# A change to a kernel

A Trainium2 kernel in raw Bass for eight cores. Each change is traced through the code before it is run; then its result is given, and at the end why.

## The inputs

From the reference program:

~~~python
kernel_name = 'mk_prb_d1_jaxref_1024_aeea22'
def setup_inputs(seed: int = 0):
    np.random.seed(seed)
    _w = jnp.asarray
    def _L0_attn_setup():
        import jax, jax.numpy as jnp
        import numpy as np
        NUM_HEADS = 16
        ENCODER_DIM = 1024
        HEAD_DIM = ENCODER_DIM // NUM_HEADS
        BATCH, SEQ_LEN = (2, 2048)
        def alibi_slopes(num_heads):
            x = (2.0 ** 8) ** (1.0 / num_heads)
            return jnp.asarray([1.0 / x ** (i + 1) for i in range(num_heads)], dtype=jnp.float32)
        key = jax.random.key(seed)
        ks = jax.random.split(key, 9)
        d = ENCODER_DIM
        s = 0.02
        return {'inputs': jax.random.normal(ks[0], (BATCH, SEQ_LEN, d), dtype=jnp.float32), 'Wq': jax.random.normal(ks[1], (d, d), dtype=jnp.float32) * s, 'bq': jax.random.normal(ks[2], (d,), dtype=jnp.float32) * s, 'Wk': jax.random.normal(ks[3], (d, d), dtype=jnp.float32) * s, 'bk': jax.random.normal(ks[4], (d,), dtype=jnp.float32) * s, 'Wv': jax.random.normal(ks[5], (d, d), dtype=jnp.float32) * s, 'bv': jax.random.normal(ks[6], (d,), dtype=jnp.float32) * s, 'Wo': jax.random.normal(ks[7], (d, d), dtype=jnp.float32) * s, 'bo': jax.random.normal(ks[8], (d,), dtype=jnp.float32) * s}
    _L0_attn_in = _L0_attn_setup()
    def _L0_ffn_setup():
        import jax, jax.numpy as jnp
        import numpy as np
        D_IN, D_HID = (1024, 4096)
        def _ternary(key, shape):
            return jax.random.randint(key, shape, -1, 2).astype(jnp.float32)
        def _tlin(x, w, s):
            return jnp.einsum('bsi,oi->bso', x, w) * s
        key = jax.random.key(seed)
        ks = jax.random.split(key, 12)
        inv = lambda fan: 1.0 / np.sqrt(fan).astype(np.float32)
        return {'x': jax.random.normal(ks[0], (4, 2048, D_IN), dtype=jnp.float32), 'w1_w': _ternary(ks[1], (D_HID, D_IN)), 'w1_s': jax.random.uniform(ks[2], (D_HID,), dtype=jnp.float32) * inv(D_IN), 'w2_w': _ternary(ks[3], (D_HID, D_IN)), 'w2_s': jax.random.uniform(ks[4], (D_HID,), dtype=jnp.float32) * inv(D_IN), 'h1_w': _ternary(ks[5], (D_HID, D_HID)), 'h1_s': jax.random.uniform(ks[6], (D_HID,), dtype=jnp.float32) * inv(D_HID), 'h2_w': _ternary(ks[7], (D_HID, D_HID)), 'h2_s': jax.random.uniform(ks[8], (D_HID,), dtype=jnp.float32) * inv(D_HID), 'w3_w': _ternary(ks[9], (D_IN, D_HID)), 'w3_s': jax.random.uniform(ks[10], (D_IN,), dtype=jnp.float32) * inv(D_HID)}
    _L0_ffn_in = _L0_ffn_setup()
    _d = {
        "L0_attn_inputs": _L0_attn_in["inputs"],
        "L0_attn_Wq": _L0_attn_in["Wq"],
        "L0_attn_bq": _L0_attn_in["bq"],
        "L0_attn_Wk": _L0_attn_in["Wk"],
        "L0_attn_bk": _L0_attn_in["bk"],
        "L0_attn_Wv": _L0_attn_in["Wv"],
        "L0_attn_bv": _L0_attn_in["bv"],
        "L0_attn_Wo": _L0_attn_in["Wo"],
        "L0_attn_bo": _L0_attn_in["bo"],
        "L0_ffn_w1_w": _L0_ffn_in["w1_w"],
        "L0_ffn_w1_s": _L0_ffn_in["w1_s"],
        "L0_ffn_w2_w": _L0_ffn_in["w2_w"],
        "L0_ffn_w2_s": _L0_ffn_in["w2_s"],
        "L0_ffn_h1_w": _L0_ffn_in["h1_w"],
        "L0_ffn_h1_s": _L0_ffn_in["h1_s"],
        "L0_ffn_h2_w": _L0_ffn_in["h2_w"],
        "L0_ffn_h2_s": _L0_ffn_in["h2_s"],
        "L0_ffn_w3_w": _L0_ffn_in["w3_w"],
        "L0_ffn_w3_s": _L0_ffn_in["w3_s"],
    }
    _x0 = _d["L0_attn_inputs"]
    _d["L0_attn_inputs"] = jax.random.normal(jax.random.fold_in(jax.random.key(seed), 1), (4, 4096, 1024), dtype=_x0.dtype)
    del _x0
    return _d
~~~

## The kernel

This version passes the check below. Parts that the changes do not touch are left out, as marked.

~~~python
import math
from contextlib import ExitStack
import numpy as np
import concourse.bass as bass
import concourse.mybir as mybir
from concourse.bass_utils import run_bass_kernel_spmd
F32 = mybir.dt.float32
BF16 = mybir.dt.bfloat16
AF = mybir.ActivationFunctionType
ALU = mybir.AluOpType
B, S, E, H, D = 4, 4096, 1024, 16, 64
DH, QC, NKT = 4096, 2048, 32
THRESH = 64.0
EPS = 1e-5
_xb = (2.0 ** 8) ** (1.0 / H)
SLOPES32 = [float(np.float32(1.0 / _xb ** (i + 1))) for i in range(H)]
def _kt0(h):
    lo = 3968.0 - THRESH / SLOPES32[h]
    return 0 if lo <= 0 else min(NKT - 1, int(math.ceil(lo / 128.0)))
KT0 = [_kt0(h) for h in range(H)]
NP = H // 2
PK0 = [min(KT0[2 * P], KT0[2 * P + 1]) for P in range(NP)]
P0 = [min(P for P in range(NP) if PK0[P] <= kt) for kt in range(NKT)]
KOFF = [sum(NKT - PK0[p] for p in range(P)) * 128 for P in range(NP)]
NPT = sum(NKT - k for k in PK0)
VOFF = [sum(NP - P0[k] for k in range(kt)) * 192 for kt in range(NKT)]
PAIR_ORDER = [7, 0, 6, 1, 5, 2, 4, 3]
BASE = 16512
XN_AT, V_AT, K_AT, Q_AT, TAB_AT = 0, 65536, 116224, 150016, 182784
DYN_AT = TAB_AT + 3840
HN = [342, 342, 340]
TOK = [0, 684, 1368]
A_SZ = 16 * 342 * 2
P0_AT = 65792
P1_AT = P0_AT + 4 * A_SZ
C_AT = P1_AT + 4 * A_SZ
SLOT_OF = [i % 7 if i < 14 else (i - 14) % 3 for i in range(NKT)]
SLOT_NEXT = [next((j for j in range(i + 1, NKT) if SLOT_OF[j] == SLOT_OF[i]), None) for i in range(NKT)]
SLOT_USE = [sum(SLOT_OF[j] == SLOT_OF[i] for j in range(i + 1)) for i in range(NKT)]
def v_units(kt, hf):
    pa = max(P0[kt], 4 * hf)
    return [("V", kt, pa, 4 * hf + 4)] if pa < 4 * hf + 4 else []
def k_units(c, hf):
    return [("K", P, c, 0) for P in range(4 * hf + 3, 4 * hf - 1, -1) if PK0[P] < 4 * c + 4]
def tile_units(kt):
    u = v_units(kt, 1) + v_units(kt, 0)
    return u + k_units(kt // 4, 1) + k_units(kt // 4, 0) if kt % 4 == 0 else u
AFTER = [[] for _ in range(NKT)]
# ... lines 49 to 55 left out
UNITS = [u for a in AFTER for u in a]
UNIT0 = [sum(len(a) for a in AFTER[:i]) for i in range(NKT)]
NU = len(UNITS)
V_DONE = {kt: max(n for n, u in enumerate(UNITS) if u[0] == "V" and u[1] == kt) + 1 for kt in range(NKT)}
BATCHES = [[(qc, P, k) for k in range(kt, min(kt + 2, NKT))]
           for qc in range(4) for P in PAIR_ORDER for kt in range(PK0[P], NKT, 2)]
NB = len(BATCHES)
def sides(P, kt):
    return [s for s in (0, 1) if kt >= KT0[2 * P + s]]
N0 = {}
_n = 0
for _b in BATCHES:
    for _ev in _b:
        N0[_ev] = _n
        _n += len(sides(_ev[1], _ev[2]))
NS = _n
GROUP = {(qc, P): qc * NP + k for qc in range(4) for k, P in enumerate(PAIR_ORDER)}
G_END = {GROUP[qc, P]: N0[qc, P, NKT - 1] + len(sides(P, NKT - 1)) for qc in range(4) for P in range(NP)}
G_OF = {GROUP[k]: k for k in GROUP}
def attention_order():
    steps, fill = {}, []
    pend, done = [], 0
    ffn = [(k, u) for u in range(128) for k in ("w1", "w2")]
    todo, count, urgent = 0, {}, []
    for b in range(NB + 1):
        items = BATCHES[b - 1] if b else []
        for i in range(3):
            if i == 1 and urgent:
                pass
            if i < len(items):
                qc, P, kt = items[i]
                at = steps.setdefault((b, i), [])
                if kt == NKT - 1:
                    while len(pend) >= 2:
                        at.append(pend[0].pop(0))
                        if not pend[0]:
                            pend.pop(0)
                            done += 1
                            if done % NP == 0:
                                count[done // NP - 1] = 6
                    at.append(("end", GROUP[qc, P]))
                    pend.append([(s, GROUP[qc, P]) for s in range(8)])
                if pend:
                    at.append(pend[0].pop(0))
                    if not pend[0]:
                        pend.pop(0)
                        done += 1
                        if done % NP == 0:
                            count[done // NP - 1] = 6
                for q in list(count):
                    count[q] -= 1
                    if count[q] == 0:
                        del count[q]
                        urgent += [("wo", 8 * q + fo) for fo in range(8)]
        if b < NB:
            if urgent:
                fill.append(urgent.pop(0))
            else:
                fill.append(ffn[todo])
                todo += 1
    rest = [s for g in pend for s in g]
    fill += ffn[todo:] + urgent + [("wo", 24 + fo) for fo in range(8)]
    return steps, rest, fill
STEPS, STEPS_LEFT, FILL = attention_order()
NF = len(FILL)
FIDX = {t: f for f, t in enumerate(FILL)}
F_BANKS = [[6, 7][f % 2] if f < NB else [6, 7, 0, 1, 2, 5][(f - NB) % 6] for f in range(NF)]
F_LAST = {bk: max(f for f in range(NF) if F_BANKS[f] == bk) for bk in (0, 1, 2, 5, 6, 7)}
F_PREV = [max([g for g in range(f) if F_BANKS[g] == F_BANKS[f]], default=None) for f in range(NF)]
def store_pieces(tc):
    got = []
    for p in range(3):
        a, b = max(tc * 512, TOK[p]), min(tc * 512 + 512, TOK[p] + 2 * HN[p])
        if a < b:
            got.append((p, a, b))
    return got
def u_of(u):
    return u // 2, 2 * (u // 64) + u % 2
HO_CNT = [sum(len(store_pieces(u_of(v)[1])) for v in range(u % 3, u + 1, 3)) for u in range(128)]
HO_END = [[HO_CNT[max(v for v in range(64 * T + 64) if v % 3 == k)] for k in range(3)] for T in range(2)]
def ac_of(w):
    return w % 2 if w < 24 else w - 24
AC_CNT = [sum(ac_of(v) == ac_of(w) for v in range(w + 1)) for w in range(32)]
USES, USE_OF = [], {}
_c = ["C0", "C1", "C2"]
for _p in range(3):
    for _s, _ring, _m in ((0, _c + ["E0", "E1"], 32), (1, [_c[2], _c[0], _c[1], "F0"], 32),
                          (2, [_c[2], _c[0], _c[1], "G0", "G1"], 8)):
        for _k in range(_m):
# ... lines 145 to 147 left out
USE_K = {USE_OF[k]: k for k in USE_OF}
USE_CNT = [sum(USES[v][3] == USES[u][3] for v in range(u + 1)) for u in range(len(USES))]
USE_PREV = [max([v for v in range(u) if USES[v][3] == USES[u][3]], default=None) for u in range(len(USES))]
PRODUCTS = ["h11", "h21", "t4", "t2", "t3", "t1", "h22"]
C11, U2, U3, C21, U4, C22, C12 = range(7)
FREES = [None, C11, C21, U2, U3, C22, C12]
SUM_OF = {3: 2, 4: 3, 5: 1, 6: 4}
def build_nc():
    nc = bass.Bass("TRN2", target_bir_lowering=False)
    es = ExitStack()
    xk = nc.dram_tensor("xk", [NKT, 128, E], F32, kind="ExternalInput").ap()
    xT = nc.dram_tensor("xT", [8, 128, QC], F32, kind="ExternalInput").ap()
    WD = {n: nc.dram_tensor(n, [E, E], F32, kind="ExternalInput").ap() for n in ("Wq", "Wk", "Wv", "Wo")}
    cvec = nc.dram_tensor("cvec", [128, 200], F32, kind="ExternalInput").ap()
    w12 = nc.dram_tensor("w12", [32, 128, 2, 8, 128], F32, kind="ExternalInput").ap()
    h1sl = nc.dram_tensor("h1sl", [32, 128, 32, 128], F32, kind="ExternalInput").ap()
    h2sl = nc.dram_tensor("h2sl", [32, 128, 32, 128], F32, kind="ExternalInput").ap()
    w3sl = nc.dram_tensor("w3sl", [8, 128, 32, 128], F32, kind="ExternalInput").ap()
    out = nc.dram_tensor("out", [8, 128, QC], F32, kind="ExternalOutput").ap()
    h_d = nc.dram_tensor("h_d", [3, 128, 32, 684], BF16, kind="Internal").ap()
    w3_d = nc.dram_tensor("w3_d", [8, 128, 32, 128], BF16, kind="Internal").ap()
    acc_d = nc.dram_tensor("acc_d", [8, 128, QC], F32, kind="Internal").ap()
    nc.alloc_sbuf_tensor("arena", [128, 106368], BF16)
    def sb(name, shape, dt, at):
        return nc.alloc_sbuf_tensor_at(name, shape, dt, offset=BASE + at).ap()
    XN = sb("XN", [128, 2, 2, 8, 1024], BF16, XN_AT)
    V = sb("V", [128, NPT * 192], BF16, V_AT)
    K = sb("K", [128, NPT * 128], BF16, K_AT)
    Q = sb("Q", [128, 4, 8, 512], BF16, Q_AT)
    Wk = sb("Wk", [128, 8, 1024], BF16, Q_AT)
    Wv = sb("Wv", [128, 8, 1024], BF16, Q_AT + 16384)
    cv = sb("cv", [128, 200], F32, TAB_AT)
    p2 = sb("p2", [128, 512], F32, TAB_AT + 800)
    ws = sb("ws", [128, 64], F32, TAB_AT + 2848)
    idb = sb("idb", [128, 128], BF16, TAB_AT + 3104)
    st = sb("st", [128, 4, 16], F32, TAB_AT + 3360)
    eps = sb("eps", [128, 1], F32, TAB_AT + 3616)
    xin = [sb(f"xin{i}", [128, 1024], F32, DYN_AT + 4096 * i if i < 3 else V_AT + 2304 + 4096 * (i - 3))
           for i in range(7)]
    xnb = [sb(f"xnb{i}", [128, 1024], BF16, DYN_AT + 12288 + 2048 * i if i < 2 else V_AT) for i in range(3)]
    idf = sb("idf", [128, 128], F32, DYN_AT + 24576)
    XV = [sb(f"XV{i}", [128, 8, 128], BF16, DYN_AT + 16384 + 2048 * i) for i in range(4)]
    Wq = sb("Wq", [128, 8, 1024], BF16, 49152)
    eT = [sb(f"eT{i}", [128, 512], BF16, DYN_AT + 1024 * i if i < 6 else 47104 + 1024 * (i - 6)) for i in range(8)]
    CA = [sb(f"CA{i}", [128, 512], F32, DYN_AT + 6144 + 4096 * i) for i in range(2)]
    CB = [sb(f"CB{i}", [128, 512], F32, DYN_AT + 8192 + 4096 * i) for i in range(2)]
    DN = sb("DN", [128, 512], F32, 45056)
    TH = [sb(f"TH{i}", [128, 512], F32, DYN_AT + 14336 + 2048 * i) for i in range(2)]
    HO = [sb(f"HO{i}", [128, 512], BF16, DYN_AT + 18432 + 1024 * i) for i in range(3)]
    AC = [sb(f"AC{i}", [128, 512], F32, DYN_AT + 21504 + 2048 * i if i < 2 else 32768 + 2048 * (i - 2))
# ... lines 198 to 200 left out
    A = {k: sb("A" + k, [128, 16, 342], BF16, A_SZ * i if i < 6 else DYN_AT + 11008)
         for i, k in enumerate(("h11", "h21", "h22", "t1", "t2", "t3", "t4"))}
    HP = sb("HP", [128, 32, 684], BF16, P0_AT)
    HQ = sb("HQ", [128, 32, 684], BF16, P1_AT)
    SLOT = {n: sb("W" + n, [128, 32, 128], BF16, at) for n, at in (
        ("C0", C_AT), ("C1", C_AT + 8192), ("C2", C_AT + 16384), ("E0", 131072), ("E1", 139264),
        ("F0", P0_AT), ("G0", 0), ("G1", 8192))}
    BS = [sb(f"BS{i}", [128, 16, 128], BF16, at) for i, at in enumerate(
        [DYN_AT + 11008 + A_SZ, C_AT + 24576] + [P0_AT + 8192 + 4096 * i for i in range(6)])]
    G = [[sb(f"G{k}{i}", [128, 2, 342], F32, DYN_AT + 2752 * (2 * k + i)) for i in range(2)] for k in range(2)]
    TF = [[sb(f"TF{k}{i}", [128, 342], F32, P1_AT + 1376 * (2 * k + i)) for i in range(2)] for k in range(2)]
    R = {k: sb("R" + k, [128, 342], F32, DYN_AT + 1376 * i)
         for i, k in enumerate(("p1", "u2", "u3", "c11", "c12", "c21", "c22"))}
    UO = [sb(f"UO{i}", [128, 2, 342], F32, 16384 + 5504 * i) for i in range(3)]
    XO = [sb(f"XO{i}", [128, 2, 342], F32, 16384 + 5504 * i + 2752) for i in range(3)]
    PS2 = [nc.alloc_psum_tensor(f"PS{i}", [128, 1024], F32).ap() for i in range(4)]
    BK = [PS2[i // 2][:, (i % 2) * 512:(i % 2 + 1) * 512] for i in range(8)]
    def sem(n):
        return es.enter_context(nc.semaphore(n))
# ... lines 220 to 235 left out
    s_tr, s_ev, s_xv, s_u, s_ue = sem("s_tr"), sem("s_ev"), sem("s_xv"), sem("s_u"), sem("s_ue")
    s_tab, s_ones = sem("s_tab"), sem("s_ones")
    s_q, s_qa, s_qd = sem("s_q"), sem("s_qa"), sem("s_qd")
    s_qk, s_exp, s_av, s_ca, s_cb = sem("s_qk"), sem("s_exp"), sem("s_av"), sem("s_ca"), sem("s_cb")
    s_dn, s_rd, s_nm, s_ctx = sem("s_dn"), sem("s_rd"), sem("s_nm"), sem("s_ctx")
# ... lines 241 to 244 left out
    one2 = float(np.frombuffer(np.uint32(0x3F803F80).tobytes(), np.float32)[0])
    ones = V.bitcast(F32).rearrange("p (t c) -> p t c", c=96)[:, :, 32:64]
    def own(d, qc):
        return XN[:, 0, qc // 2, d, (qc % 2) * 512:(qc % 2 + 1) * 512]
    def xn_at(kt):
        c0 = (kt % 16) * 64
        return XN[:, :, kt // 16, :, c0:c0 + 64]
    def halves(pp, n):
        return PS2[pp].rearrange("p (h c) -> p h c", h=2)[:, :, 0:n]
    def unit_bank(n):
        return 3 + n % 5
    def q_evict_count(m, par):
        return sum(PAIR_ORDER[v % 8] % 2 == par for v in range(m + 1))
    Q_LAST = {unit_bank(NU + m): m for m in range(27, 32)}
    def quarters(p, j):
        r1, r2 = [SLOT[USES[USE_OF[p, 1, 2 * j + i]][3]] for i in range(2)]
        return r1[:, 0:16, :], r1[:, 16:32, :], r2[:, 0:16, :], r2[:, 16:32, :]
    def arrived(e, u):
        e.wait_ge(l_use[USES[u][3]], 16 * USE_CNT[u])
    def tensor_program(e):
# ... lines 265 to 295 left out
        def q_evicted(m):
            if PAIR_ORDER[m % 8] % 2 == 0:
                e.wait_ge(s_qa, q_evict_count(m, 0))
            else:
                e.wait_ge(s_qd, q_evict_count(m, 1))
# ... lines 301 to 311 left out
        def fill(f, lo, hi):
            kind, k = FILL[f]
            bank = BK[F_BANKS[f]]
            if lo == 0:
                if F_PREV[f] is not None:
                    e.wait_ge(s_fd, F_PREV[f] + 1)
                elif F_BANKS[f] > 5:
                    q_evicted(Q_LAST[F_BANKS[f]])
                if kind == "w1" and k % 2 == 0:
                    e.wait_ge(l_w12[k // 2 % 3], 16 * (k // 6 + 1))
                if kind == "wo" and k % 8 == 0:
                    e.wait_ge(l_wo, 16)
                    e.wait_ge(s_ctx, k + 8)
            for i in range(lo, hi):
                if kind == "wo":
                    qc, fo = k // 8, k % 8
                    t = e.matmul(bank, Wo[:, i, fo * 128:(fo + 1) * 128], Q[:, qc, i, :], start=(i == 0), stop=(i == 7))
                else:
                    j, tc = u_of(k)
                    t = e.matmul(bank, W12[j % 3][:, 0 if kind == "w1" else 1, i, :], own(i, tc),
                                 start=(i == 0), stop=(i == 7))
            if hi == 8:
                t.then_inc(s_f, 1)
        def scores(qc, P, kt):
# ... lines 336 to 339 left out
            if n >= 4:
                e.wait_ge(s_exp, n + len(sides(P, kt)) - 4)
            elif n == 2:
                q_evicted(Q_LAST[5])
            for k, s in enumerate(sides(P, kt)):
                e.matmul(BK[[0, 1, 2, 5][(n + k) % 4]], K[64 * s:64 * s + 64, ko:ko + 128],
                         Q[64 * s:64 * s + 64, qc, P, :], start=True, stop=True,
                         tile_position=(64 * s, 0)).then_inc(s_qk, 1)
        def values(qc, P, kt):
            n, g = N0[qc, P, kt], GROUP[qc, P]
            for k, s in enumerate(sides(P, kt)):
                first = kt == KT0[2 * P + s]
                e.wait_ge(s_exp, n + k + 1)
                if first and g:
                    e.wait_ge((s_ca, s_cb)[s], g)
                elif first:
                    q_evicted(Q_LAST[3 + s])
                vo = VOFF[kt] + (P - P0[kt]) * 192 + 64 * s
                e.matmul(BK[3 + s], V[:, vo:vo + 128], eT[(n + k) % 8][:, :], start=first,
                         stop=(kt == NKT - 1)).then_inc(s_av, 1)
        e.wait_ge(s_ones, 4)
        e.wait_ge(s_ue, NU)
        for b in range(NB + 1):
            prev = BATCHES[b - 1] if b else []
# ... lines 364 to 373 left out
            if b < NB:
                fill(b, 6, 8)
        e.wait_ge(s_exp, NS)
        for f in range(NB, NF):
            fill(f, 0, 8)
        for p in range(3):
            n = HN[p]
            for k in range(32):
                u, pp = USE_OF[p, 0, k], k % 4
                W = SLOT[USES[u][3]]
# ... lines 384 to 401 left out
            def bank_of(j, r):
                return BK[(7 * j + r) % 8]
            def bank_empty(j, r):
                q = 7 * j + r
                if q < 8:
                    e.wait_ge(s_g1, 32 * p + 29 + q // 2)
                elif (q - 8) % 7 == 0:
                    e.wait_ge(s_p1, 16 * p + (q - 8) // 7 + 1)
                else:
                    e.wait_ge(s_cm, 112 * p + (q - 8) // 7 * 7 + FREES[(q - 8) % 7] + 1)
            def product(j, r, W, lo, hi):
                for c in range(lo, hi):
                    m = e.matmul(bank_of(j, r)[:, 0:n], W[:, c, :], A[PRODUCTS[r]][:, c, 0:n],
                                 start=(c == 0), stop=(c == 15))
                if hi == 16:
                    m.then_inc(s_pr, 1)
# ... lines 418 to 441 left out
            for i in range(8):
                u, pp = USE_OF[p, 2, i], i % 4
                W = SLOT[USES[u][3]]
# ... lines 445 to 461 left out
    def scalar_program(e):
        def deviation(i):
            s = st[:, i % 4, :]
            e.wait_ge(s_ag, i + 1)
            e.activation(s[:, 14:15], s[:, 13:14], AF.Sqrt, bias=eps[:, 0:1], scale=1.0).then_inc(s_sd, 1)
# ... lines 467 to 469 left out
        for i in range(NKT):
            if i + 3 < NKT:
                deviation(i + 3)
            e.wait_ge(s_tr, i + 1)
            e.copy(xn_at(31 - i).rearrange("p h d r -> p d h r"),
                   BK[i % 2].bitcast(BF16).rearrange("p (d h r) -> p d h r", h=2, r=64)).then_inc(s_ev, 1)
            for n, (kind, a, b, c) in enumerate(AFTER[i], UNIT0[i]):
                bank = BK[unit_bank(n)]
                e.wait_ge(s_u, n + 1)
                if kind == "V":
                    kt, pa, m = a, b, c - b
                    vo = VOFF[kt] + (pa - P0[kt]) * 192
                    e.copy(V[:, vo:vo + m * 192].rearrange("p (m s r) -> p m s r", s=3, r=64)[:, :, 0:3:2, :],
                           bank[:, 0:m * 128].rearrange("p (m s r) -> p m s r", s=2, r=64)).then_inc(s_ue, 1)
                else:
# ... lines 485 to 487 left out
                    e.activation(K[:, ko:ko + w].rearrange("p (t h r) -> p h t r", h=2, r=64),
                                 bank[:, 0:w].rearrange("p (h t r) -> p h t r", h=2, r=64), AF.Identity,
                                 bias=cv[:, P:P + 1], scale=1.0).then_inc(s_ue, 1)
        e.wait_ge(s_u, NU)
        for m in range(32):
# ... lines 493 to 497 left out
        def gate(f):
            kind, k = FILL[f]
            if kind == "w1":
                j, tc = u_of(k)
                e.wait_ge(s_f, f + 1)
                if k >= 2:
                    e.wait_ge(s_fd, FIDX["w2", k - 2] + 1)
                e.activation(TH[k % 2][:, :], BK[F_BANKS[f]], AF.Tanh, bias=0.0,
                             scale=ws[:, j % 32:j % 32 + 1]).then_inc(s_th, 1)
        e.wait_ge(s_q, 32)
        e.wait_ge(s_tab, 1)
        for b in range(NB + 1):
            if b < NB:
                for qc, P, kt in BATCHES[b]:
                    n = N0[qc, P, kt]
                    for k, s in enumerate(sides(P, kt)):
                        h = 2 * P + s
                        e.wait_ge(s_qk, n + k + 1)
                        e.activation(eT[(n + k) % 8][:, :], BK[[0, 1, 2, 5][(n + k) % 4]], AF.Exp,
                                     bias=p2[:, h * 32 + kt:h * 32 + kt + 1], scale=0.125).then_inc(s_exp, 1)
            for i in range(2):
                for step, g in STEPS.get((b, i), ()):
                    if step == "end":
                        e.wait_ge(s_av, G_END[g])
                        if g >= 2:
                            e.wait_ge(s_ctx, g - 1)
                        e.copy(CA[g % 2][:, :], BK[3]).then_inc(s_ca, 1)
            if b < NB:
                gate(b)
        for f in range(NB, NF - 8):
            gate(f)
        for fo in range(8):
            e.wait_ge(s_fd, NF - 7 + fo)
            e.dma_start(acc_d[fo][:, 1536:2048], AC[fo][:, :]).then_inc(l_ac[fo], 16)
        def load_sum(p, i):
            q, n, t0 = (8 * p + i) % 3, HN[p], TOK[p]
            e.wait_ge(l_out[q], 16 * ((8 * p + i) // 3))
            e.dma_start(UO[q][:, :, 0:n], acc_d[i][:, t0:t0 + 2 * n].rearrange("p (h c) -> p h c", h=2)).then_inc(l_acc[q], 16)
            e.dma_start(XO[q][:, :, 0:n], xT[i][:, t0:t0 + 2 * n].rearrange("p (h c) -> p h c", h=2)).then_inc(l_xo[q], 16)
        def attention_stored(qc):
            for a in range(8):
                if qc == 3 or a < 2:
                    e.wait_ge(l_ac[a], 16 * max(AC_CNT[w] for w in range(8 * qc + 8) if ac_of(w) == a))
# ... lines 541 to 571 left out
            def gelu2(j, r, name, hf, t):
                e.wait_ge(s_cm, 112 * p + 7 * j + r + 1)
                c0 = 112 + j + 16 * hf
                e.activation(HQ[:, j + 16 * hf, t * n:(t + 1) * n], R[name][:, 0:n], AF.Gelu, bias=0.0,
                             scale=cv[:, c0:c0 + 1]).then_inc(s_g2, 1)
# ... lines 577 to 600 left out
    def vector_program(e):
        def statistics(i):
            s, x = st[:, i % 4, :], xin[SLOT_OF[i]]
            e.wait_ge(l_x[SLOT_OF[i]], 16 * SLOT_USE[i])
            if i >= 4:
                e.wait_ge(s_ap, i - 3)
            e.bn_stats(s[:, 0:6], x[:, 0:512])
            e.bn_stats(s[:, 6:12], x[:, 512:1024]).then_inc(s_bn, 1)
            e.wait_ge(s_bn, i + 1)
            e.bn_aggr(s[:, 12:14], s[:, 0:12]).then_inc(s_ag, 1)
        def normalise(i):
            s = st[:, i % 4, :]
            e.wait_ge(s_sd, i + 1)
            e.reciprocal(s[:, 15:16], s[:, 14:15]).then_inc(s_rc, 1)
            e.wait_ge(s_rc, i + 1)
            if i >= 3:
                e.wait_ge(s_tr, i - 2)
            e.tensor_scalar(xnb[i % 3][:, :], xin[SLOT_OF[i]][:, :], s[:, 12:13], s[:, 15:16],
                            ALU.subtract, ALU.mult).then_inc(s_ap, 1)
        def ones_at(k0, k1):
            return ones[:, VOFF[k0] // 192:VOFF[k1] // 192, :]
# ... lines 622 to 627 left out
        for i in range(NKT):
# ... lines 629 to 632 left out
            if i == 14:
                e.memset(ones_at(2, 16), one2).then_inc(s_ones, 1)
            if i == 1:
                e.memset(ones[:, VOFF[16] // 192:, :], one2).then_inc(s_ones, 1)
                e.wait_ge(l_cv, 16)
                for h in range(H):
                    e.tensor_scalar(p2[:, h * 32:(h + 1) * 32], cv[:, 168:200], -4095.0, SLOPES32[h],
                                    ALU.add, ALU.mult)
                e.tensor_scalar(ws[:, 0:32], cv[:, 16:48], 0.5, None, ALU.mult).then_inc(s_ones, 1)
                e.wait_ge(s_ones, 2)
                e.tensor_tensor(ws[:, 32:64], ws[:, 0:32], cv[:, 48:80], ALU.mult).then_inc(s_tab, 1)
        e.wait_ge(s_tr, 30)
        e.memset(ones_at(0, 2), one2).then_inc(s_ones, 1)
        e.wait_ge(s_u, NU)
        for m in range(32):
            qc, P = m // 8, PAIR_ORDER[m % 8]
            if P % 2 == 1:
                e.wait_ge(s_q, m + 1)
                e.tensor_scalar(Q[:, qc, P, :], BK[unit_bank(NU + m)], cv[:, 8 + P:9 + P], None,
                                ALU.add).then_inc(s_qd, 1)
        def norm_step(step, g):
            qc, P = G_OF[g]
            ca, cb = CA[g % 2], CB[g % 2]
            if step == 0:
                e.wait_ge(s_ca, g + 1)
                if g:
                    e.wait_ge(s_ctx, g)
                e.tensor_copy(DN[0:64, :], ca[64:128, :])
            elif step == 1:
                e.wait_ge(s_cb, g + 1)
                e.tensor_copy(DN[64:128, :], cb[0:64, :]).then_inc(s_dn, 1)
            elif step < 6:
                c = step - 2
                e.wait_ge(s_dn, g + 1)
                e.reciprocal(DN[:, 128 * c:128 * c + 128], DN[:, 128 * c:128 * c + 128]).then_inc(s_rd, 1)
            elif step == 6:
                e.wait_ge(s_rd, 4 * g + 4)
                e.tensor_tensor(ca[0:64, :], ca[0:64, :], DN[0:64, :], ALU.mult)
                e.tensor_tensor(ca[64:128, :], cb[64:128, :], DN[64:128, :], ALU.mult).then_inc(s_nm, 1)
            else:
                e.wait_ge(s_nm, g + 1)
                e.tensor_scalar(Q[:, qc, P, :], ca[:, :], cv[:, 144 + P:145 + P], None, ALU.add).then_inc(s_ctx, 1)
        def finish_fill(f):
            kind, k = FILL[f]
            bank = BK[F_BANKS[f]]
            if kind == "w1":
                e.wait_ge(s_th, k + 1)
                e.scalar_tensor_tensor(TH[k % 2][:, :], TH[k % 2][:, :], 1.0, bank, ALU.add, ALU.mult).then_inc(s_fd, 1)
            elif kind == "w2":
                hid = u_of(k)[0] % 32
                e.wait_ge(s_f, f + 1)
                e.wait_ge(s_fd, FIDX["w1", k] + 1)
                if k >= 3:
                    e.wait_ge(l_ho[k % 3], 16 * HO_CNT[k - 3])
                e.scalar_tensor_tensor(HO[k % 3][:, :], bank, ws[:, 32 + hid:33 + hid], TH[k % 2][:, :],
                                       ALU.mult, ALU.mult).then_inc(s_fd, 1)
            else:
                fo, a = k % 8, ac_of(k)
                e.wait_ge(s_f, f + 1)
                if AC_CNT[k] > 1:
                    e.wait_ge(l_ac[a], 16 * (AC_CNT[k] - 1))
                e.tensor_scalar(AC[a][:, :], bank, cv[:, 152 + fo:153 + fo], None, ALU.add).then_inc(s_fd, 1)
        e.wait_ge(s_q, 32)
        for b in range(NB + 1):
            for i in range(2):
                for step, g in STEPS.get((b, i), ()):
                    if step == "end":
                        e.wait_ge(s_av, G_END[g])
                        if g >= 2:
                            e.wait_ge(s_ctx, g - 1)
                        e.tensor_copy(CB[g % 2][:, :], BK[4]).then_inc(s_cb, 1)
                    else:
                        norm_step(step, g)
            if b < NB:
                finish_fill(b)
        for step, g in STEPS_LEFT:
            norm_step(step, g)
# ... lines 710 to 751 left out
            def pieces(j, lo, hi):
                for q in range(lo, hi):
                    if j < 16:
                        half_sum(j, q // 2 + 1, q % 2)
            def combine(j, r, dst, a, prod, op):
                bank = BK[(7 * j + prod) % 8]
                e.wait_ge(s_pr, 112 * p + 7 * j + prod + 1)
                if j == 0 and r == 0:
                    e.wait_ge(s_ct, 80 * p + 80)
                    e.wait_ge(s_df, 64 * p + 64)
                e.tensor_tensor(R[dst][:, 0:n], R[a][:, 0:n], bank[:, 0:n], op).then_inc(s_cm, 1)
# ... lines 763 to 801 left out
    def gpsimd_program(e):
# ... lines 803 to 807 left out
        def load_kv_weights(hf):
            c = slice(512 * hf, 512 * hf + 512)
            e.dma_start(Wv[:, :, c], WD["Wv"][:, c].rearrange("(d p) j -> p d j", p=128)).then_inc(l_wv[hf], 16)
            e.dma_start(Wk[:, :, c], WD["Wk"][:, c].rearrange("(d p) j -> p d j", p=128)).then_inc(l_wk[hf], 16)
# ... lines 812 to 825 left out
        def load_gated(j):
            e.dma_start(W12[j % 3][:, :, :, :], w12[j % 32]).then_inc(l_w12[j % 3], 16)
# ... lines 828 to 832 left out
        def load_use(u):
            _, layer, i, slot = USES[u]
            if layer == 2:
                e.wait_ge(l_w3[i], 16)
            e.dma_start(SLOT[slot][:, :, :], (h1sl, h2sl, w3_d)[layer][i]).then_inc(l_use[slot], 16)
# ... lines 838 to 850 left out
        for b in range(NB + 1):
            for i in range(2):
                for step, g in STEPS.get((b, i), ()):
                    if step == "end" and G_OF[g] == (3, 5):
                        e.wait_ge(s_av, G_END[g])
                        load_use(3)
                        load_use(4)
# ... lines 858 to 880 left out
    def sync_program(e):
        def load_x(i):
            e.dma_start(xin[SLOT_OF[i]][:, :], xk[31 - i]).then_inc(l_x[SLOT_OF[i]], 16)
# ... lines 884 to 896 left out
        def after_fill(f):
            kind, k = FILL[f]
            if kind == "w2":
                j, tc = u_of(k)
                e.wait_ge(s_fd, f + 1)
                for p, a, b in store_pieces(tc):
                    e.dma_start(h_d[p][:, j % 32, a - TOK[p]:b - TOK[p]],
                                HO[k % 3][:, a - tc * 512:b - tc * 512]).then_inc(l_ho[k % 3], 16)
            elif kind == "wo" and k < 24:
                e.wait_ge(s_fd, f + 1)
                e.dma_start(acc_d[k % 8][:, k // 8 * 512:k // 8 * 512 + 512], AC[ac_of(k)][:, :]).then_inc(l_ac[ac_of(k)], 16)
        def load_h(p, c):
            e.dma_start(HP[:, 4 * c:4 * c + 4, 0:2 * HN[p]], h_d[p][:, 4 * c:4 * c + 4, 0:2 * HN[p]]).then_inc(l_hp[c], 16)
        def gated_stored(T):
            for q in range(3):
                e.wait_ge(l_ho[q], 16 * HO_END[T][q])
        for b in range(NB + 1):
            for i in range(2):
                for step, g in STEPS.get((b, i), ()):
                    if step == "end" and G_OF[g] == (3, 5):
                        e.wait_ge(s_av, G_END[g])
                        gated_stored(0)
                        for c in range(3):
                            load_h(0, c)
                    elif step == "end" and G_OF[g] == (3, 4):
                        e.wait_ge(s_av, G_END[g])
                        for c in range(3, 5):
                            load_h(0, c)
            if b < NB:
                after_fill(b)
        e.wait_ge(s_av, NS)
        for c in range(5, 8):
            load_h(0, c)
# ... lines 930 to 942 left out
        def _(e):
            sync_program(e)
        @blk.gpsimd
        def _(e):
            gpsimd_program(e)
        @blk.tensor
        def _(e):
            tensor_program(e)
        @blk.scalar
        def _(e):
            scalar_program(e)
        @blk.vector
        def _(e):
            vector_program(e)
    es.close()
    return nc
def own_rows(par):
    return (np.arange(NKT)[:, None] * 128 + par * 64 + np.arange(64)[None, :]).reshape(-1)
# ... lines 961 to 963 left out
    def col(n, k):
        return np.asarray(ins[n], f32).reshape(k, 128).T
    def slab(w):
        o, i = w.shape
        return np.ascontiguousarray(np.asarray(w, f32).reshape(o // 128, 128, i // 128, 128).transpose(0, 3, 2, 1))
# ... lines 969 to 982 left out
        for at, n, k in ((0, "L0_attn_bk", 8), (8, "L0_attn_bq", 8), (16, "L0_ffn_w1_s", 32),
                         (48, "L0_ffn_w2_s", 32), (80, "L0_ffn_h1_s", 32), (112, "L0_ffn_h2_s", 32),
                         (144, "L0_attn_bv", 8), (152, "L0_attn_bo", 8), (160, "L0_ffn_w3_s", 8)):
# ... lines 986 to 992 left out
def kernel(**inputs):
    in_maps = make_inputs(inputs)
    nc = build_nc()
    res = run_bass_kernel_spmd(nc, in_maps, core_ids=list(range(8)))
    o = np.empty((B, S, E), dtype=np.float32)
    for c in range(8):
        o[c // 2, own_rows(c % 2)] = res.results[c]["out"].reshape(E, QC).T
    return o
~~~

## The check

Each version is built for the chip and then run in the instruction-level simulator with its race detector on. The run must end, and the outputs must be finite and agree with the reference within bounds. A version can fail by a data race, a semaphore race, a deadlock, NaN or inf, wrong values, a read of memory that it has not written, or a refusal by the build. The simulator fills memory that was never written with NaN and refuses most reads of bytes that still belong to an earlier tile.

## Change 1, to the kernel above

~~~diff
--- before.py
+++ after.py
@@ -23,10 +23,10 @@
 P0 = [min(P for P in range(NP) if PK0[P] <= kt) for kt in range(NKT)]
 KOFF = [sum(NKT - PK0[p] for p in range(P)) * 128 for P in range(NP)]
 NPT = sum(NKT - k for k in PK0)
-VOFF = [sum(NP - P0[k] for k in range(kt)) * 192 for kt in range(NKT)]
+VOFF = [sum(NP - P0[k] for k in range(kt)) * 130 for kt in range(NKT)]
 PAIR_ORDER = [7, 0, 6, 1, 5, 2, 4, 3]
 BASE = 16512
-XN_AT, V_AT, K_AT, Q_AT, TAB_AT = 0, 65536, 116224, 150016, 182784
+XN_AT, XIN_AT, V_AT, K_AT, Q_AT, TAB_AT = 0, 65536, 81904, 116224, 150016, 182784
 DYN_AT = TAB_AT + 3840
 HN = [342, 342, 340]
 TOK = [0, 684, 1368]
@@ -72,51 +72,32 @@
 GROUP = {(qc, P): qc * NP + k for qc in range(4) for k, P in enumerate(PAIR_ORDER)}
 G_END = {GROUP[qc, P]: N0[qc, P, NKT - 1] + len(sides(P, NKT - 1)) for qc in range(4) for P in range(NP)}
 G_OF = {GROUP[k]: k for k in GROUP}
-def attention_order():
-    steps, fill = {}, []
-    pend, done = [], 0
-    ffn = [(k, u) for u in range(128) for k in ("w1", "w2")]
-    todo, count, urgent = 0, {}, []
-    for b in range(NB + 1):
-        items = BATCHES[b - 1] if b else []
-        for i in range(3):
-            if i == 1 and urgent:
-                pass
-            if i < len(items):
-                qc, P, kt = items[i]
-                at = steps.setdefault((b, i), [])
-                if kt == NKT - 1:
-                    while len(pend) >= 2:
-                        at.append(pend[0].pop(0))
-                        if not pend[0]:
-                            pend.pop(0)
-                            done += 1
-                            if done % NP == 0:
-                                count[done // NP - 1] = 6
-                    at.append(("end", GROUP[qc, P]))
-                    pend.append([(s, GROUP[qc, P]) for s in range(8)])
-                if pend:
-                    at.append(pend[0].pop(0))
-                    if not pend[0]:
-                        pend.pop(0)
-                        done += 1
-                        if done % NP == 0:
-                            count[done // NP - 1] = 6
-                for q in list(count):
-                    count[q] -= 1
-                    if count[q] == 0:
-                        del count[q]
-                        urgent += [("wo", 8 * q + fo) for fo in range(8)]
-        if b < NB:
-            if urgent:
-                fill.append(urgent.pop(0))
-            else:
-                fill.append(ffn[todo])
-                todo += 1
-    rest = [s for g in pend for s in g]
-    fill += ffn[todo:] + urgent + [("wo", 24 + fo) for fo in range(8)]
-    return steps, rest, fill
-STEPS, STEPS_LEFT, FILL = attention_order()
+G_BATCH = {GROUP[qc, P]: b + 1 for b, evs in enumerate(BATCHES) for qc, P, kt in evs if kt == NKT - 1}
+G_DONE = {b: g for g, b in G_BATCH.items()}
+M_OF, M_TR = {}, {}
+_m = 0
+for _b in range(NB + 2):
+    for _ev in BATCHES[_b] if _b < NB else ():
+        for _k in range(len(sides(_ev[1], _ev[2]))):
+            M_OF[N0[_ev] + _k] = _m
+            _m += 1
+    if _b - 1 in G_DONE:
+        M_TR[G_DONE[_b - 1]] = _m
+        _m += 1
+NM = _m
+def filler_order():
+    fill, ffn = [], [(k, u) for u in range(128) for k in ("w1", "w2")]
+    urgent, todo = [], 0
+    for b in range(NB):
+        if b - 4 in G_DONE and G_DONE[b - 4] % NP == NP - 1:
+            urgent += [("wo", G_DONE[b - 4] // NP * 8 + fo) for fo in range(8)]
+        if urgent:
+            fill.append(urgent.pop(0))
+        else:
+            fill.append(ffn[todo])
+            todo += 1
+    return fill + ffn[todo:] + [("wo", 24 + fo) for fo in range(8)]
+FILL = filler_order()
 NF = len(FILL)
 FIDX = {t: f for f, t in enumerate(FILL)}
 F_BANKS = [[6, 7][f % 2] if f < NB else [6, 7, 0, 1, 2, 5][(f - NB) % 6] for f in range(NF)]
@@ -171,7 +152,7 @@
     def sb(name, shape, dt, at):
         return nc.alloc_sbuf_tensor_at(name, shape, dt, offset=BASE + at).ap()
     XN = sb("XN", [128, 2, 2, 8, 1024], BF16, XN_AT)
-    V = sb("V", [128, NPT * 192], BF16, V_AT)
+    V = sb("V", [128, NPT * 130], BF16, V_AT)
     K = sb("K", [128, NPT * 128], BF16, K_AT)
     Q = sb("Q", [128, 4, 8, 512], BF16, Q_AT)
     Wk = sb("Wk", [128, 8, 1024], BF16, Q_AT)
@@ -182,16 +163,15 @@
     idb = sb("idb", [128, 128], BF16, TAB_AT + 3104)
     st = sb("st", [128, 4, 16], F32, TAB_AT + 3360)
     eps = sb("eps", [128, 1], F32, TAB_AT + 3616)
-    xin = [sb(f"xin{i}", [128, 1024], F32, DYN_AT + 4096 * i if i < 3 else V_AT + 2304 + 4096 * (i - 3))
+    xin = [sb(f"xin{i}", [128, 1024], F32, DYN_AT + 4096 * i if i < 3 else XIN_AT + 2048 + 4096 * (i - 3))
            for i in range(7)]
-    xnb = [sb(f"xnb{i}", [128, 1024], BF16, DYN_AT + 12288 + 2048 * i if i < 2 else V_AT) for i in range(3)]
+    xnb = [sb(f"xnb{i}", [128, 1024], BF16, DYN_AT + 12288 + 2048 * i if i < 2 else XIN_AT) for i in range(3)]
     idf = sb("idf", [128, 128], F32, DYN_AT + 24576)
     XV = [sb(f"XV{i}", [128, 8, 128], BF16, DYN_AT + 16384 + 2048 * i) for i in range(4)]
     Wq = sb("Wq", [128, 8, 1024], BF16, 49152)
     eT = [sb(f"eT{i}", [128, 512], BF16, DYN_AT + 1024 * i if i < 6 else 47104 + 1024 * (i - 6)) for i in range(8)]
-    CA = [sb(f"CA{i}", [128, 512], F32, DYN_AT + 6144 + 4096 * i) for i in range(2)]
-    CB = [sb(f"CB{i}", [128, 512], F32, DYN_AT + 8192 + 4096 * i) for i in range(2)]
-    DN = sb("DN", [128, 512], F32, 45056)
+    C = [sb(f"C{i}", [128, 4, 2, 64], BF16, DYN_AT + 6144 + 1024 * i) for i in range(2)]
+    RC = sb("RC", [128, 2, 2, 4], F32, DYN_AT + 8192)
     TH = [sb(f"TH{i}", [128, 512], F32, DYN_AT + 14336 + 2048 * i) for i in range(2)]
     HO = [sb(f"HO{i}", [128, 512], BF16, DYN_AT + 18432 + 1024 * i) for i in range(3)]
     AC = [sb(f"AC{i}", [128, 512], F32, DYN_AT + 21504 + 2048 * i if i < 2 else 32768 + 2048 * (i - 2))
@@ -237,13 +217,15 @@
     s_tab, s_ones = sem("s_tab"), sem("s_ones")
     s_q, s_qa, s_qd = sem("s_q"), sem("s_qa"), sem("s_qd")
     s_qk, s_exp, s_av, s_ca, s_cb = sem("s_qk"), sem("s_exp"), sem("s_av"), sem("s_ca"), sem("s_cb")
-    s_dn, s_rd, s_nm, s_ctx = sem("s_dn"), sem("s_rd"), sem("s_nm"), sem("s_ctx")
+    s_rd, s_tp = sem("s_rd"), sem("s_tp")
     s_f, s_th, s_tm, s_fd = sem("s_f"), sem("s_th"), sem("s_tm"), sem("s_fd")
     s_h1, s_g1, s_df, s_ct = sem("s_h1"), sem("s_g1"), sem("s_df"), sem("s_ct")
     s_pr, s_bs, s_p1, s_cm, s_g2 = sem("s_pr"), sem("s_bs"), sem("s_p1"), sem("s_cm"), sem("s_g2")
     s_w3, s_ux, s_uo = sem("s_w3"), sem("s_ux"), sem("s_uo")
-    one2 = float(np.frombuffer(np.uint32(0x3F803F80).tobytes(), np.float32)[0])
-    ones = V.bitcast(F32).rearrange("p (t c) -> p t c", c=96)[:, :, 32:64]
+    ones = V.rearrange("p (t s c) -> p t s c", s=2, c=65)[:, :, :, 64:65]
+    RING = [0, 1, 2, 5]
+    def side_bank(s):
+        return BK[3 + s][:, 0:260].rearrange("p (b c) -> p b c", c=65)
     def own(d, qc):
         return XN[:, 0, qc // 2, d, (qc % 2) * 512:(qc % 2 + 1) * 512]
     def xn_at(kt):
@@ -321,7 +303,7 @@
                     e.wait_ge(l_w12[k // 2 % 3], 16 * (k // 6 + 1))
                 if kind == "wo" and k % 8 == 0:
                     e.wait_ge(l_wo, 16)
-                    e.wait_ge(s_ctx, k + 8)
+                    e.wait_ge(s_exp, M_TR[k + 7] + 1)
             for i in range(lo, hi):
                 if kind == "wo":
                     qc, fo = k // 8, k % 8
@@ -338,26 +320,35 @@
             if kt == PK0[P]:
                 q_evicted(8 * qc + PAIR_ORDER.index(P))
             if n >= 4:
-                e.wait_ge(s_exp, n + len(sides(P, kt)) - 4)
+                e.wait_ge(s_exp, M_OF[n] + len(sides(P, kt)) - 4)
             elif n == 2:
                 q_evicted(Q_LAST[5])
             for k, s in enumerate(sides(P, kt)):
-                e.matmul(BK[[0, 1, 2, 5][(n + k) % 4]], K[64 * s:64 * s + 64, ko:ko + 128],
+                e.matmul(BK[RING[M_OF[n + k] % 4]], K[64 * s:64 * s + 64, ko:ko + 128],
                          Q[64 * s:64 * s + 64, qc, P, :], start=True, stop=True,
                          tile_position=(64 * s, 0)).then_inc(s_qk, 1)
         def values(qc, P, kt):
             n, g = N0[qc, P, kt], GROUP[qc, P]
             for k, s in enumerate(sides(P, kt)):
                 first = kt == KT0[2 * P + s]
-                e.wait_ge(s_exp, n + k + 1)
+                e.wait_ge(s_exp, M_OF[n + k] + 1)
                 if first and g:
                     e.wait_ge((s_ca, s_cb)[s], g)
                 elif first:
                     q_evicted(Q_LAST[3 + s])
-                vo = VOFF[kt] + (P - P0[kt]) * 192 + 64 * s
-                e.matmul(BK[3 + s], V[:, vo:vo + 128], eT[(n + k) % 8][:, :], start=first,
-                         stop=(kt == NKT - 1)).then_inc(s_av, 1)
-        e.wait_ge(s_ones, 4)
+                vo = VOFF[kt] + (P - P0[kt]) * 130 + 65 * s
+                for qb in range(4):
+                    t = e.matmul(side_bank(s)[:, qb, :], eT[(n + k) % 8][:, 128 * qb:128 * qb + 128], V[:, vo:vo + 65],
+                                 start=(first and qb == 0), stop=(kt == NKT - 1), skip_group_check=True)
+                t.then_inc(s_av, 1)
+        def transposed(g):
+            e.wait_ge(s_exp, M_TR[g] - 3)
+            e.wait_ge(s_cb, g + 1)
+            bank = BK[RING[M_TR[g] % 4]].bitcast(BF16)
+            for qb in range(4):
+                t = e.transpose(bank[:, 128 * qb:128 * qb + 128], C[g % 2][:, qb, :, :].rearrange("p s r -> p (s r)"), idb[:, :])
+            t.then_inc(s_tp, 1)
+        e.wait_ge(s_ones, 3)
         e.wait_ge(s_ue, NU)
         for b in range(NB + 1):
             prev = BATCHES[b - 1] if b else []
@@ -371,9 +362,12 @@
                 fill(b, 4, 6)
             if len(prev) == 2:
                 values(*prev[1])
+            if b - 1 in G_DONE:
+                transposed(G_DONE[b - 1])
             if b < NB:
                 fill(b, 6, 8)
-        e.wait_ge(s_exp, NS)
+        transposed(31)
+        e.wait_ge(s_exp, M_TR[31])
         for f in range(NB, NF):
             fill(f, 0, 8)
         for p in range(3):
@@ -478,9 +472,9 @@
                 e.wait_ge(s_u, n + 1)
                 if kind == "V":
                     kt, pa, m = a, b, c - b
-                    vo = VOFF[kt] + (pa - P0[kt]) * 192
-                    e.copy(V[:, vo:vo + m * 192].rearrange("p (m s r) -> p m s r", s=3, r=64)[:, :, 0:3:2, :],
-                           bank[:, 0:m * 128].rearrange("p (m s r) -> p m s r", s=2, r=64)).then_inc(s_ue, 1)
+                    vo = VOFF[kt] + (pa - P0[kt]) * 130
+                    e.copy(V[:, vo:vo + m * 130].rearrange("p (m c) -> p m c", c=65)[:, :, 0:64],
+                           bank[:, 0:m * 128].rearrange("p (m r) -> p m r", r=64)).then_inc(s_ue, 1)
                 else:
                     P, cb = a, b
                     t0, t1 = max(4 * cb, PK0[P]), 4 * cb + 4
@@ -506,6 +500,11 @@
                              scale=ws[:, j % 32:j % 32 + 1]).then_inc(s_th, 1)
         e.wait_ge(s_q, 32)
         e.wait_ge(s_tab, 1)
+        def context(g):
+            qc, P = G_OF[g]
+            e.wait_ge(s_tp, g + 1)
+            e.activation(Q[:, qc, P, :], BK[RING[M_TR[g] % 4]].bitcast(BF16)[:, 0:512], AF.Identity,
+                         bias=cv[:, 144 + P:145 + P], scale=1.0).then_inc(s_exp, 1)
         for b in range(NB + 1):
             if b < NB:
                 for qc, P, kt in BATCHES[b]:
@@ -513,17 +512,13 @@
                     for k, s in enumerate(sides(P, kt)):
                         h = 2 * P + s
                         e.wait_ge(s_qk, n + k + 1)
-                        e.activation(eT[(n + k) % 8][:, :], BK[[0, 1, 2, 5][(n + k) % 4]], AF.Exp,
+                        e.activation(eT[(n + k) % 8][:, :], BK[RING[M_OF[n + k] % 4]], AF.Exp,
                                      bias=p2[:, h * 32 + kt:h * 32 + kt + 1], scale=0.125).then_inc(s_exp, 1)
-            for i in range(2):
-                for step, g in STEPS.get((b, i), ()):
-                    if step == "end":
-                        e.wait_ge(s_av, G_END[g])
-                        if g >= 2:
-                            e.wait_ge(s_ctx, g - 1)
-                        e.copy(CA[g % 2][:, :], BK[3]).then_inc(s_ca, 1)
+            if b - 1 in G_DONE:
+                context(G_DONE[b - 1])
             if b < NB:
                 gate(b)
+        context(31)
         for f in range(NB, NF - 8):
             gate(f)
         for fo in range(8):
@@ -618,7 +613,7 @@
             e.tensor_scalar(xnb[i % 3][:, :], xin[SLOT_OF[i]][:, :], s[:, 12:13], s[:, 15:16],
                             ALU.subtract, ALU.mult).then_inc(s_ap, 1)
         def ones_at(k0, k1):
-            return ones[:, VOFF[k0] // 192:VOFF[k1] // 192, :]
+            return ones[:, VOFF[k0] // 130:VOFF[k1] // 130, :, :]
         e.memset(eps[:, :], EPS)
         e.memset(idf[:, :], 1.0).then_inc(s_idf, 1)
         for i in range(3):
@@ -631,9 +626,9 @@
             if i + 2 < NKT:
                 normalise(i + 2)
             if i == 14:
-                e.memset(ones_at(2, 16), one2).then_inc(s_ones, 1)
+                e.memset(ones_at(0, 3), 1.0).then_inc(s_ones, 1)
             if i == 1:
-                e.memset(ones[:, VOFF[16] // 192:, :], one2).then_inc(s_ones, 1)
+                e.memset(ones[:, VOFF[3] // 130:, :, :], 1.0).then_inc(s_ones, 1)
                 e.wait_ge(l_cv, 16)
                 for h in range(H):
                     e.tensor_scalar(p2[:, h * 32:(h + 1) * 32], cv[:, 168:200], -4095.0, SLOPES32[h],
@@ -641,8 +636,6 @@
                 e.tensor_scalar(ws[:, 0:32], cv[:, 16:48], 0.5, None, ALU.mult).then_inc(s_ones, 1)
                 e.wait_ge(s_ones, 2)
                 e.tensor_tensor(ws[:, 32:64], ws[:, 0:32], cv[:, 48:80], ALU.mult).then_inc(s_tab, 1)
-        e.wait_ge(s_tr, 30)
-        e.memset(ones_at(0, 2), one2).then_inc(s_ones, 1)
         e.wait_ge(s_u, NU)
         for m in range(32):
             qc, P = m // 8, PAIR_ORDER[m % 8]
@@ -650,28 +643,17 @@
                 e.wait_ge(s_q, m + 1)
                 e.tensor_scalar(Q[:, qc, P, :], BK[unit_bank(NU + m)], cv[:, 8 + P:9 + P], None,
                                 ALU.add).then_inc(s_qd, 1)
-        def norm_step(step, g):
-            qc, P = G_OF[g]
-            ca, cb = CA[g % 2], CB[g % 2]
-            if step == 0:
-                e.wait_ge(s_ca, g + 1)
-                if g:
-                    e.wait_ge(s_ctx, g)
-                e.tensor_copy(DN[0:64, :], ca[64:128, :])
-            elif step == 1:
-                e.wait_ge(s_cb, g + 1)
-                e.tensor_copy(DN[64:128, :], cb[0:64, :]).then_inc(s_dn, 1)
-            elif step < 6:
-                c = step - 2
-                e.wait_ge(s_dn, g + 1)
-                e.reciprocal(DN[:, 128 * c:128 * c + 128], DN[:, 128 * c:128 * c + 128]).then_inc(s_rd, 1)
-            elif step == 6:
-                e.wait_ge(s_rd, 4 * g + 4)
-                e.tensor_tensor(ca[0:64, :], ca[0:64, :], DN[0:64, :], ALU.mult)
-                e.tensor_tensor(ca[64:128, :], cb[64:128, :], DN[64:128, :], ALU.mult).then_inc(s_nm, 1)
-            else:
-                e.wait_ge(s_nm, g + 1)
-                e.tensor_scalar(Q[:, qc, P, :], ca[:, :], cv[:, 144 + P:145 + P], None, ALU.add).then_inc(s_ctx, 1)
+        def normalised(g):
+            e.wait_ge(s_av, G_END[g])
+            if g >= 2:
+                e.wait_ge(s_tp, g - 1)
+            for s in range(2):
+                e.reciprocal(RC[:, g % 2, s, :], side_bank(s)[:, :, 64]).then_inc(s_rd, 1)
+            for s in range(2):
+                e.wait_ge(s_rd, 2 * g + s + 1)
+                e.tensor_tensor(C[g % 2][:, :, s, :], side_bank(s)[:, :, 0:64],
+                                RC[:, g % 2, s, :].unsqueeze(2).to_broadcast([128, 4, 64]), ALU.mult
+                                ).then_inc((s_ca, s_cb)[s], 1)
         def finish_fill(f):
             kind, k = FILL[f]
             bank = BK[F_BANKS[f]]
@@ -694,19 +676,10 @@
                 e.tensor_scalar(AC[a][:, :], bank, cv[:, 152 + fo:153 + fo], None, ALU.add).then_inc(s_fd, 1)
         e.wait_ge(s_q, 32)
         for b in range(NB + 1):
-            for i in range(2):
-                for step, g in STEPS.get((b, i), ()):
-                    if step == "end":
-                        e.wait_ge(s_av, G_END[g])
-                        if g >= 2:
-                            e.wait_ge(s_ctx, g - 1)
-                        e.tensor_copy(CB[g % 2][:, :], BK[4]).then_inc(s_cb, 1)
-                    else:
-                        norm_step(step, g)
+            if b in G_DONE:
+                normalised(G_DONE[b])
             if b < NB:
                 finish_fill(b)
-        for step, g in STEPS_LEFT:
-            norm_step(step, g)
         for f in range(NB, NF):
             finish_fill(f)
         for p in range(3):
@@ -849,9 +822,9 @@
                 load_use(0)
                 load_use(1)
         for b in range(NB + 1):
-            for i in range(2):
-                for step, g in STEPS.get((b, i), ()):
-                    if step == "end" and G_OF[g] == (3, 5):
+            for g in [G_DONE[b]] if b in G_DONE else ():
+                if True:
+                    if G_OF[g] == (3, 5):
                         e.wait_ge(s_av, G_END[g])
                         load_use(3)
                         load_use(4)
@@ -911,14 +884,14 @@
             for q in range(3):
                 e.wait_ge(l_ho[q], 16 * HO_END[T][q])
         for b in range(NB + 1):
-            for i in range(2):
-                for step, g in STEPS.get((b, i), ()):
-                    if step == "end" and G_OF[g] == (3, 5):
+            for g in [G_DONE[b]] if b in G_DONE else ():
+                if True:
+                    if G_OF[g] == (3, 5):
                         e.wait_ge(s_av, G_END[g])
                         gated_stored(0)
                         for c in range(3):
                             load_h(0, c)
-                    elif step == "end" and G_OF[g] == (3, 4):
+                    elif G_OF[g] == (3, 4):
                         e.wait_ge(s_av, G_END[g])
                         for c in range(3, 5):
                             load_h(0, c)
~~~

### Trace

1. The diff, in order.
- `VOFF` steps 130 instead of 192; `V` moves to 81904, the `xin`/`xnb` spares to `XIN_AT` 65536.
- `attention_order` and `STEPS` go. `G_BATCH`, `G_DONE`, `M_OF`, `M_TR`, `filler_order` come.
- `CA`, `CB`, `DN` go; `C` (2 x 1024 bytes) and `RC` (64 bytes) come.
- `s_dn`, `s_nm`, `s_ctx` go; `s_tp` comes; `s_exp` also counts contexts; `ones` is one column per side.
- Tensor: `values` has `eT` stationary, four blocks per bank 3 or 4; `transposed(g)` uses the ring 0, 1, 2, 5; the wait after the loop is `M_TR[31]`.
- Scalar: new V copy, `context(g)`. Vector: ones in two memsets, `normalised(g)`.
- GpSimd and sync: triggers use `G_DONE`.

2. Space. `KT0` gives `PK0` = 30, 29, 27, 23, 15, 0, 0, 0, so `NPT` = 2+3+5+9+17+96 = 132. V takes 132*260 = 34320 bytes, and 81904+34320 = 116224, exactly `K_AT`. `xin6` spans 79872 to 83968, so it overlaps the first 2064 bytes of V. Is that overlap safe? kt 0 to 2 hold nine tiles, 2340 bytes, so the memset at `i == 1` from `VOFF[3] // 130` = 9 starts past `xin6`. `ones_at(0, 3)` runs at i = 14. Slot 6 serves x tiles 6 and 13 only, and `normalise(13)` ran at i = 11; Vector's own wait for `s_ap` >= 14 in `statistics(17)`, at i = 14 ahead of this memset, covers its read. V units for kt 2 and below need x tile 29 or later, behind `s_tr`. The overlap closes.

3. Ones and V writes. The tile is [64 values, one, 64 values, one]. The copy views `m * 130` as 2m rows of 65 and writes 0:64; the source gives 2m rows of 64. The memset writes column 64 only, so the bytes are disjoint. `s_ones` gets increments at the first memset, at `ws`, and at i = 14: three, and the Tensor program waits for 3. Every column read by `V[:, vo:vo + 65]` is written.

4. `values`. Output [128, 65] fp32 per block, 4*65 = 260 columns, inside one bank. Only `first and qb == 0` starts. Would blocks 1 to 3 add to stale sums? The Trainium skill's PSUM page says that the starting matmul clears the bits over the whole bank in the quadrants it writes, and that later matmuls overwrite where bits are clear. Blocks occupy disjoint columns, and sides use different banks, so the sums are right. A new group's first write waits on `s_ca` or `s_cb` >= g, behind the multiply that read the old bank.

5. `normalised`. `reciprocal` reads column 64 of each block into `RC[:, g % 2, s, :]`, [128, 4] on both sides. Each multiply waits `s_rd` >= 2g+s+1 and has one PSUM input. `C[g % 2]` is reused after `s_tp` >= g-1, which counts the transposes of groups up to g-2. `C` and `RC` lie in the old `CA`/`CB` bytes, past `eT`'s 6144, before `TH` at 14336. No unwritten byte is read.

6. Ring numbering. The table loop numbers the sides of batch b, then the transpose of a group with `_b - 1 in G_DONE`. Scalar runs exps of batch b, then `context` under `b - 1 in G_DONE`: the same order, so `s_exp` equals the ring count. A score of `len` sides waits for `M_OF[n] + len - 4`; its last entry is m = M_OF+len-1, and m-3 is the needed value. `transposed` waits `M_TR[g] - 3`, which frees entry m-4. For n < 4 no transpose has been inserted. Within the loop, each reuse is ordered.

7. Could the loop deadlock? Take a group ending in batch e. Tensor runs its last values at b = e+1; Vector normalises at e+1 needing only `s_av` and `s_tp` of g-2, which was transposed earlier (two groups last at least two batches). Tensor transposes at e+2, Scalar's context at e+2 needs only that, and `gate(b)` follows. Fill b needs `s_fd` of fill b-2, which Vector finishes before it normalises at b-1. No cycle among printed lines.

8. Values of the transpose. `C` viewed as [query, (s r)] becomes [(s r), query] in bf16 columns 128*qb, with even, aligned runs, which the PSUM page says land correctly. `context` adds `cv[:, 144 + P]` and writes `Q[:, qc, P, :]` after all scores of that group. The wo fill waits `M_TR[k + 7] + 1`, so Q is complete there.

9. Overlays. At the end of (3, 5) `load_h` fills HP chunks 0 to 2 up to 82208, while V from kt 15 starts at 81904+45*260 = 93604. At (3, 4), chunks reach 93152, and kt 23 starts at 101924. The remaining chunks wait for all of `s_av`. These close.

10. The tail of attention. `transposed(31)` is followed by `e.wait_ge(s_exp, M_TR[31])`, then fills NB onward. Which bank holds transpose 31? Sides per query chunk: 83 for heads 0 to 10 and 160 for the rest, 243; NS = 972, NM = 1004, `M_TR[31]` = 1003, 1003 % 4 = 3, so bank 5. `context(31)` reads it and raises `s_exp` from 1003 to 1004. The wait for 1003 covers only entries before it, so it does not include that read.

11. Who next writes bank 5? Batches per chunk are 16+1+16+2+16+3+9+5 = 68, so NB = 272. `F_BANKS` gives fill 277 bank 5, and `F_PREV[277]` is None. The `elif` needs a bank above 5, so no bank wait is made. Fill 277 is ("w2", 126), since 248 gated fills precede 272. Does an earlier fill wait on the context? Fill 272 waits `s_fd` >= 271, fill 273 waits `s_fd` >= 272; both are finished from gates before `context(31)`. Fills 274 to 276 take banks 0, 1, 2 with no bank wait. Fill 276 waits on `l_w12[0]`, the load for j = 63, whose slot predecessor j = 60 was used by fills 264 to 267. The gate of that load is in left-out GpSimd lines; no printed line ties it to the context. The first Tensor wait for `s_exp` 1004 is fill 280, after 277.

12. So Scalar's read of bank 5 and Tensor's fill 277 have no printed edge. The old wait for NS covered every Scalar read of the ring. Five fills of eight 512-column matmuls run in between, so the read probably finishes first in time, yet no semaphore says so. The PSUM page asks for a semaphore guard per bank and quadrant.

13. The forecast. Layout, accumulation, ring inside the loop and progress all close. The fault that remains is the unordered pair on bank 5: `context(31)` reading and fill 277 writing, since `wait_ge(s_exp, M_TR[31])` stops one short. A data race is expected to be reported first; only a detector that goes by simulated time would let it through.

Verdict before the run: it fails with a data race (chance of passing: 27 in 100).

### Result

The version was refused by the build.

~~~text
AssertionError: SBUF tensor V_44 offset=98416 not aligned to 32
  line 968, in kernel: nc = build_nc()
  line 155, in build_nc: V = sb("V", [128, NPT * 130], BF16, V_AT)
  line 153, in sb: return nc.alloc_sbuf_tensor_at(name, shape, dt, offset=BASE + at).ap()
~~~

## Trying a fix

The allocator refuses V because its offset, 98416, is not a multiple of 32. `sb` adds `BASE` 16512 and `V_AT` 81904; 16512 is 516*32, but 81904 is 2559*32+16. The changed address line set `V_AT` to `K_AT` less 132*260 = 34320 bytes, and 34320 itself leaves 16 over 32. V must start aligned and end by 116224. 81888 does both, ending at 116208, or 116224 when padded; moving up would reach K. The other new addresses, `XIN_AT`, `C` and `RC`, are aligned. The build hid the separate bank 5 fault of steps 10 to 12: the wait after `transposed(31)` is satisfied at 1003, before `context(31)` makes it 1004. It has to count that read, and this one wait covers every later fill.

~~~diff
--- before.py
+++ after.py
@@ -27,5 +27,5 @@
 PAIR_ORDER = [7, 0, 6, 1, 5, 2, 4, 3]
 BASE = 16512
-XN_AT, XIN_AT, V_AT, K_AT, Q_AT, TAB_AT = 0, 65536, 81904, 116224, 150016, 182784
+XN_AT, XIN_AT, V_AT, K_AT, Q_AT, TAB_AT = 0, 65536, 81888, 116224, 150016, 182784
 DYN_AT = TAB_AT + 3840
 HN = [342, 342, 340]
@@ -368,5 +368,5 @@
                 fill(b, 6, 8)
         transposed(31)
-        e.wait_ge(s_exp, M_TR[31])
+        e.wait_ge(s_exp, M_TR[31] + 1)
         for f in range(NB, NF):
             fill(f, 0, 8)
~~~

V now starts at 98400, 3075*32. `xin6` overlaps its first 2080 bytes, still below the 2340 that the late memset covers. HP chunks 0 to 4 end at 93152, below kt 15 at 93588. The longer wait needs only `transposed(31)`, issued before it, so it cannot block. Left-out lines that assume the old V layout and unexecuted forms such as the broadcast multiply remain the risk, but the printed order closes. Chance of passing: 72 in 100.

The patched version passed the check.

The run confirms that V's new place is accepted and that the whole program passes; it was not run on a chip. The `M_TR[31] + 1` hunk was not tested alone. The first hunk cures the refusal. The second orders the bank 5 pair and holds fills 272 to 276 too; a wait before fill 277 alone would leave those five free to run beside `context(31)`. "needs only `transposed(31)`" is too narrow: Scalar must also finish its earlier exps and gates.

## Why change 1 failed

The deciding rule comes from the builder's message: the sum of `BASE` and a tensor's own place must be a multiple of 32 bytes, even for V, whose elements are 2 bytes. `BASE` is such a multiple, so each `at` must be one as well. Before the change V was protected by its start at 65536. A start worked back from `K_AT` keeps the rule only if V's size keeps it too.

On a chip. The build refuses this version, so no program exists and nothing reaches a chip.

The trace in hindsight. Step 2 went wrong. It computed "34320 bytes, and 81904+34320 = 116224, exactly `K_AT`" and went on to overlap, without adding `BASE` or dividing the start. It assumed that a placement that fits is accepted. The printed offsets hint at the granularity: 800, 2848, 3104, 3360, 3616, 1376, 2752 and `A_SZ` (10944) are all multiples of 32, and 81904 is not. Step 13 carried the gap on: its "Layout, accumulation, ring inside the loop and progress all close" is false for the layout, and its forecast that a data race would be reported first was wrong.

Steps 10 to 13 named a second fault, with sound counts. No run showed it: the build stopped the failing version first, and the patched version already had the longer wait. Its pass shows that the added order is compatible with the rest, not that the detector would have reported the pair. In step 11, fill 280 is the first explicit wait for 1004, but fill 278 already waits indirectly: its `s_fd` count needs `gate(272)`, which Scalar issues after `context(31)`. Fill 277 comes before both, so the finding stands on the printed lines; the gate of the load that fill 276 waits for is left out.

To carry over. When a change moves a hand-placed SBUF tensor, add the base and check the start offset against the allocator's 32-byte rule, as well as checking that the bytes fit; a start worked back from the next tensor's address deserves this most.
